# A change to a kernel

A Trainium2 kernel in raw Bass. Each change is traced through the code before it is run; then its result is given, and at the end why.

## The inputs

The reference program's inputs, by name, type and shape:

~~~text
x: float32 [16, 512, 512]
ctx_768: float32 [16, 120, 384]
g_xattn: float32 [1]
g_ffn: float32 [1]
L0_xattn_Wq: float32 [512, 512]
L0_xattn_bq: float32 [512]
L0_xattn_Wk: float32 [384, 512]
L0_xattn_bk: float32 [512]
L0_xattn_Wv: float32 [384, 512]
L0_xattn_bv: float32 [512]
L0_xattn_Wo: float32 [512, 512]
L0_xattn_bo: float32 [512]
L0_ffn_weight_q: int8 [512, 512]
L0_ffn_weight_scale: float32 [512]
L0_ffn_bias: float32 [512]
~~~

## The kernel

This version passes the check below. Parts that the changes do not touch are left out, as marked.

~~~python
from contextlib import ExitStack
import numpy as np
import concourse.bass as bass
from concourse import mybir
ALU = mybir.AluOpType
ACT = mybir.ActivationFunctionType
AX = mybir.AxisListType
F32 = mybir.dt.float32
F32R = mybir.dt.float32r
BF16 = mybir.dt.bfloat16
I8 = mybir.dt.int8
I32 = mybir.dt.int32
P = 128
HEADS = 16
DH = 32
ROWG = P // DH
BANK = 512
# ... lines 18 to 21 left out
def nth(n, per, k=0):
    return n * per + k + 1
def gated_layer(nc, x, x_t, ctx_t, consts_f32, consts_bf16, consts_pick, g_xattn, g_ffn, wq, bq, wk, bk, wv, bv, wo, bo,
                wq8, w_scale, w_bias, out):
    B, S, D = x.shape
    PAIRS, _, CT, KEYS2 = ctx_t.shape
    KEYS = KEYS2 // 2
    QT = S // P
    DT = D // P
    SCALE = float(DH) ** -0.5
    assert S == BANK and D == BANK and QT == 4 and DT == 4 and HEADS == DT * ROWG and B == 2 * PAIRS and B >= 4
    x_v = x.rearrange("b (t p) d -> b t p d", t=QT)
# ... lines 34 to 39 stand in the diff
        def ps(name, shape, dt=F32):
            return ctx.enter_context(nc.psum_tensor(name, shape, dt))
        def sem(name):
            return ctx.enter_context(nc.semaphore(name))
# ... lines 44 to 50 stand in the diff
        wv_hi, wv_lo = sb("wv_hi", [P, CT, D], F32R), sb("wv_lo", [P, CT, D], F32R)
        w8_b = sb("w8_b", [P, DT, D], BF16)
        bq_c, bk_c, bv_c = sb("bq_c", [P, DT]), sb("bk_c", [P, DT]), sb("bv_c", [P, DT])
# ... lines 54 to 56 left out
        x_in = sb("x_in", [P, 2, D])
        ln_stats, ln_mv = sb("ln_stats", [P, QT, 6]), sb("ln_mv", [P, QT, 2])
        ln_var, ln_rstd = sb("ln_var", [P, QT]), sb("ln_rstd", [P, QT])
        rstd_b = sb("rstd_b", [P, S])
        xt = sb("xt", [P, DT, S])
# ... lines 62 to 75 stand in the diff
        with nc.sbuf_tensor("u_tail", [P, CT, D], F32) as u_tail:
            pass
        o_hi0, o_lo0 = sb("o_hi0", [P, DT - 1, S], F32R), sb("o_lo0", [P, DT - 1, S], F32R)
        with nc.sbuf_tensor("wk_stage", [P, CT, D], F32) as wk_stage:
            pass
        o_hi1, o_lo1 = sb("o_hi1", [P, DT - 1, S], F32R), sb("o_lo1", [P, DT - 1, S], F32R)
        o_hi_end, o_lo_end = sb("o_hi_end", [P, S], F32R), sb("o_lo_end", [P, S], F32R)
# ... lines 83 to 93 left out
        scores = ps("scores", [P, ROWG, BANK])
        pv_ps, sum_ps = ps("pv_ps", [P, BANK]), ps("sum_ps", [P, BANK])
        bank_a, bank_b = ps("bank_a", [P, BANK]), ps("bank_b", [P, BANK])
        ident_landed, picks_landed = sem("ident_landed"), sem("picks_landed")
# ... lines 98 to 107 left out
        ident_ready, q0_scaled = sem("ident_ready"), sem("q0_scaled")
# ... lines 109 to 111 left out
        consts_ready, pick_ready, gates_ready = sem("consts_ready"), sem("pick_ready"), sem("gates_ready")
# ... lines 113 to 119 left out
        x_scaled, xt_hi_done, x_split = sem("x_scaled"), sem("xt_hi_done"), sem("x_split")
# ... lines 121 to 127 stand in the diff
        max_turned, max_copied = sem("max_turned"), sem("max_copied")
        s_done, p_ready, pv_done = sem("s_done"), sem("p_ready"), sem("pv_done")
# ... lines 130 to 145 left out
        block = ctx.enter_context(nc.Block())
        x0_stage = [x_in[:, 0], x_in[:, 1], on[:], u_sb[:]]
        wq_stage, wv_stage, wo_stage = probs, x1[1][:, 0:CT], x1[0]
        mean_of, rstd0, ident_stage = inv_sum[:, 0:P], inv_sum, rstd_b[:, 0:P]
# ... lines 150 to 163 stand in the diff
            return tile[:].rearrange("p c n -> p (c n)")
        LAST = B - 1
        cen_last = [probs[:, t] for t in range(QT)]
# ... lines 167 to 173 stand in the diff
            def load(landed, dst, src):
                sp.dma_start(dst, src).then_inc(landed, 16)
            def rows(w):
                return w.rearrange("(c p) n -> p c n", p=P)
            def load_x(n, t):
                if n == 1 and t >= 2:
                    load(x1st_landed[t - 2], cen[:, t - 2, 0:D], x_v[n, t])
                else:
                    sp.wait_ge(x_stats, nth(0, QT, t) if n == 1 else nth(n, QT, t) - 2)
                    load(x_landed[t % 2], x_in[:, t % 2], x_v[n, t])
            def load_xt(n):
                if n > 0:
                    sp.wait_ge(x_split, nth(n - 1, DT, 3))
                if n == 1:
                    sp.wait_ge(q_done, nth(0, DT, 0))
                load(xt_landed, xt[:], x_t[n])
            def store_rstd(n):
                sp.wait_ge(x_pool, nth(n, 2, 1))
                sp.dma_start(rstd_v[n % 2], ln_rstd[:]).then_inc(rstd_stored, 16)
            def load_rstd(n):
                sp.wait_ge(rstd_stored, 16 * (n - 1))
                sp.wait_ge(x_scaled, nth(n - 2, DT, 3))
                load(rstd_landed, rstd_b[:], rstd_rows[n % 2].partition_broadcast(P))
            def load_residual(n, t):
                if n > 1:
                    sp.wait_ge(out_stored[n % 2][t], 16 * (n // 2))
                if n == 0:
                    sp.wait_ge(wo_lo_done, 2)
                    sp.wait_ge(bv_ready, 1)
                load(r_landed[n % 2][t], x1_of(n)[:, t], x_v[n, t])
            def load_ctx(pair):
                if pair == 1:
                    sp.wait_ge(k_done, nth(0, DT, 3))
# ... lines 207 to 212 stand in the diff
            for c in range(DT):
                load(wq_landed[c], wq_stage[:, c], rows(wq)[:, c])
            load_ctx(0)
            load(wk_landed[0], wk_stage[:, :, 0:D // 2], rows(wk)[:, :, 0:D // 2])
            load(wk_landed[1], wk_stage[:, :, D // 2:D], rows(wk)[:, :, D // 2:D])
            load_xt(0)
            for t in range(QT):
# ... lines 220 to 226 stand in the diff
                load_x(1, t)
            load(wv_landed, wv_stage, rows(wv))
            load(wo_landed, wo_stage[:], rows(wo))
            load(bv_landed, bv_c[:], bv)
            load_xt(1)
            sp.wait_ge(x_stats, nth(0, QT, 3))
            load(rest_landed, u_sb[:].bitcast(I32), rows(wq8))
            load(rest_landed, gbo_r[:], bo.partition_broadcast(P))
# ... lines 235 to 243 stand in the diff
            load_x(3, 1)
            store_rstd(2)
# ... lines 246 to 270 stand in the diff
                load_residual(i, 2)
                if is_batch(f):
# ... lines 273 to 278 stand in the diff
                if is_batch(f):
# ... lines 280 to 286 left out
            for t in range(QT):
                sp.wait_ge(out_stored[0][t], 16 * (B // 2))
                sp.wait_ge(out_stored[1][t], 16 * (B // 2 - (t in ADDED_LAST)))
            sp.wait_ge(last_stored, 16 * len(ADDED_LAST))
        @block.tensor
        def _(pe):
# ... lines 293 to 324 left out
            def project_k(pair, j, bank):
                cols, half = slice(j * P, (j + 1) * P), slice(j % 2 * KEYS2, (j % 2 + 1) * KEYS2)
                pe.wait_ge(ctx_split, pair + 1)
# ... lines 328 to 338 left out
            def scores_by_query(n, j):
                pe.wait_ge(q_ready, nth(n, DT, j))
                pe.wait_ge(k_ready, nth(n // 2, DT, j))
# ... lines 342 to 368 stand in the diff
                if i > 0 or j > 0:
                    pe.wait_ge(o_norm, nth(i, DT, j) - 1)
                for r in range(ROWG):
                    ins = pe.matmul(sum_ps[STRIPS[r], :], ones_f[0:KEYS, :], probs[0:KEYS, r], start=True, stop=True)
                ins.then_inc(sum_done, 1)
                for r in range(ROWG):
# ... lines 375 to 429 left out
            def step(i):
# ... lines 431 to 433 left out
                pair = n // 2
# ... lines 435 to 629 left out
            pe.wait_ge(pick_ready, 1)
# ... lines 631 to 639 left out
        def _(act):
            def load(landed, dst, src):
                act.dma_start(dst, src).then_inc(landed, 16)
            def high_x(n, c):
# ... lines 644 to 648 left out
                act.activation(xt_hi[:, c], xt[:, c], ACT.Copy).then_inc(xt_hi_done, 1)
            def high_wq(c):
                act.wait_ge(wq_centred, c + 1)
                act.activation(wq_hi[:, c], wq_stage[:, c], ACT.Copy).then_inc(wq_hi_done, 1)
            def high_ctx(pair):
                act.wait_ge(ctx_landed, 16 * (pair + 1))
                if pair > 0:
                    act.wait_ge(v_done, nth(2 * pair - 1, 1))
                act.activation(flat(ctx_hi), flat(ctx_sb), ACT.Copy).then_inc(ctx_hi_done, 1)
            def bias_k(pair, j, bank):
                half = 0 if pair == 0 else j % 2
                act.wait_ge(k_done, nth(pair, DT, j if pair == 0 else j // 2 * 2 + 1))
# ... lines 661 to 687 stand in the diff
                    act.wait_ge(pv_done, nth(i, DT, j) - 1)
                act.activation(probs[0:KEYS], scores[0:KEYS], ACT.Exp, scale=SCALE).then_inc(p_ready, 1)
# ... lines 690 to 694 left out
            def invert_sums(i, j):
                act.wait_ge(log_done, nth(i, DT, j))
                act.activation(inv_sum[:], inv_sum[:], ACT.Exp, scale=-1.0).then_inc(inv_ready, 1)
            def high_o(i, j):
# ... lines 699 to 703 left out
                act.activation(o_hi[i % 2][j], on[:], ACT.Copy).then_inc(o_hi_done, 1)
            def centre(m, t):
# ... lines 706 to 708 left out
                act.activation(cen[:, t % 2, 0:D], x1_of(m)[:, t], ACT.Identity, scale=-1.0,
                               bias=x1_mv[:, t, 0:1]).then_inc(cen_ready, 1)
            def quant_round(m, t):
                act.wait_ge(q_steps, nth(m, 2, t // 2))
                act.activation(cen[:, t % 2, 0:D], cen[:, t % 2, 0:D], ACT.Identity, scale=q_rec[:, t:t + 1],
                               bias=magic[:]).then_inc(scaled, 1)
            def integers(m, t):
# ... lines 716 to 718 left out
                act.activation(z_b[t % 2][:], cen[:, t % 2, 0:D], ACT.Copy, bias=-MAGIC).then_inc(z_ready, 1)
            def centre_last(t):
                act.wait_ge(x1_mean, nth(LAST, QT, t))
                act.activation(cen_last[t], x1_of(LAST)[:, t], ACT.Identity, scale=-1.0,
                               bias=x1_mv[:, t, 0:1]).then_inc(cen_ready, 1)
            def round_last(t):
                act.wait_ge(last_steps, nth(t, 2, 1))
                act.activation(cen_last[t], cen_last[t], ACT.Identity, scale=q_rec[:, t:t + 1],
                               bias=magic[:]).then_inc(scaled, 1)
            def integers_last(t):
                act.wait_ge(scaled, nth(LAST, QT, t))
                act.activation(z_last[t], cen_last[t], ACT.Copy, bias=-MAGIC).then_inc(z_ready, 1)
            def copy_zt_own(m, h, bank):
                act.wait_ge(z_turned, nth(m, 2, h))
                act.activation(zt_own, bank[:].bitcast(BF16), ACT.Copy).then_inc(zt_ready, 1)
            def copy_zt_last(t, bank):
                act.wait_ge(last_turned, t + 1)
                act.activation(zt_last[t], bank[:].bitcast(BF16)[:, 0:D], ACT.Copy).then_inc(last_zt, 1)
            def copy_zt(m, h, bank):
# ... lines 738 to 740 left out
                act.activation(zt[:].rearrange("p t c s -> p (t c s)"), bank[:].bitcast(BF16), ACT.Copy).then_inc(zt_ready, 1)
            def step(i):
# ... lines 743 to 745 left out
                pair = n // 2
                exponentials(i, 0)
                if is_batch(e):
# ... lines 749 to 760 stand in the diff
                if values_next and i > 1:
# ... lines 762 to 771 left out
                if i == 0:
                    act.wait_ge(wo_gated, 1)
                    act.activation(flat(wo_hi), flat(wo_stage), ACT.Copy).then_inc(wo_hi_done, 1)
                if is_batch(e):
# ... lines 776 to 782 stand in the diff
                exponentials(i, 2)
# ... lines 784 to 786 left out
                    bias_q(b, 2, bank_a)
# ... lines 788 to 794 stand in the diff
                if i == 0:
                    bias_k(pair, 2, bank_a)
                    bias_k(pair, 3, bank_a)
# ... lines 798 to 801 left out
                exponentials(i, 3)
# ... lines 803 to 809 stand in the diff
                if is_batch(n):
# ... lines 811 to 820 left out
                if is_batch(b):
# ... lines 822 to 827 stand in the diff
                if values_next:
                    copy_v(n, bank_a)
                    if is_batch(n + 1):
                        high_ctx(pair + 1)
# ... lines 832 to 837 stand in the diff
                exponentials(i, 1)
# ... lines 839 to 845 stand in the diff
                log_sums(i, 1)
# ... lines 847 to 853 stand in the diff
                quant_round(m, 1)
# ... lines 855 to 870 left out
            def turns_and_layers():
# ... lines 872 to 887 left out
                copy_zt_last(3, scores[:, 0])
                for k, t in enumerate(ADDED_LAST):
# ... lines 890 to 895 stand in the diff
            for c in range(DT):
# ... lines 897 to 900 left out
            for c in range(DT):
                bias_k(0, c, scores[:, c])
            high_ctx(0)
            for c in range(CT):
                act.activation(wk_hi[:, c], wk_stage[:, c], ACT.Copy).then_inc(wk_hi_done, 1)
            act.wait_ge(rstd_spread, 1)
# ... lines 907 to 918 stand in the diff
            act.activation(gates[:], gates[:], ACT.Tanh).then_inc(gates_ready, 1)
            act.preload_act_table_set("natural_log_exp_and_others")
            bias_q0(2)
            split_high(0, 1)
            bias_q0(3)
            act.wait_ge(rstd_spread, 2)
            act.activation(rstd_b[:].rearrange("q (p t) -> q t p", t=QT), sum_ps[:].rearrange("q (t p) -> q t p", t=QT),
                           ACT.Copy).then_inc(rstd_copied, 1)
# ... lines 927 to 929 left out
            high_x(1, 1)
            copy_max(0, pv_ps)
# ... lines 932 to 937 stand in the diff
            last_step()
            turns_and_layers()
        @block.vector
        def _(dve):
            def x_statistics(n, t):
# ... lines 943 to 948 left out
                else:
                    dve.wait_ge(x_landed[t % 2], 16 if n == 1 else 16 * (2 * (n - 2) + t // 2 + 2))
                    tile = x_in[:, t % 2]
# ... lines 952 to 955 left out
                dve.bn_aggr(ln_mv[:, t], ln_stats[:, t]).then_inc(x_mean, 1)
# ... lines 957 to 963 stand in the diff
            def gate_rows():
                dve.wait_ge(rest_landed, 16 * REST)
                dve.tensor_scalar(gws_r[:], gws_r[:], gates[:, 1:2], -1.0 / Q_MAX, ALU.mult, ALU.mult)
                dve.tensor_scalar(gbias_r[:], gbias_r[:], gates[:, 1:2], None, ALU.mult)
# ... lines 968 to 971 left out
            def low_x(n, c):
                dve.wait_ge(xt_hi_done, nth(n, DT, c))
                dve.tensor_tensor(xt_lo[:, c], xt[:, c], xt_hi[:, c].bitcast(F32), ALU.subtract).then_inc(x_split, 1)
            def low_ctx(pair):
                dve.wait_ge(ctx_hi_done, pair + 1)
                dve.tensor_tensor(flat(ctx_lo), flat(ctx_sb), flat(ctx_hi).bitcast(F32), ALU.subtract).then_inc(ctx_split, 1)
            def maxima(n, j):
                if j == 0 and n > 0:
                    dve.wait_ge(max_split, nth(n - 1, 1))
                dve.wait_ge(a_done, nth(n, DT, j))
                dve.tensor_reduce(row_max[:].rearrange("p (t r) j -> p r t j", r=ROWG)[:, :, :, j],
                                  scores[:, :, 0:QT * KEYS].rearrange("p r (t k) -> p r t k", t=QT),
# ... lines 984 to 997 stand in the diff
                if i > 0 or j > 0:
                    dve.wait_ge(o_split, nth(i, DT, j) - 1)
                dve.tensor_tensor(on[:], pv_ps[:], inv_sum[:], ALU.mult).then_inc(o_norm, 1)
# ... lines 1001 to 1014 left out
            def quant_factors(m, h):
                two = slice(2 * h, 2 * h + 2)
                dve.wait_ge(amax_done, nth(m, QT, 2 * h + 1))
                for t in (2 * h, 2 * h + 1):
                    dve.tensor_scalar(q_unit[:, t:t + 1], q_amax[:, t:t + 1], 1.0 / Q_MAX, 1.0, ALU.mult,
                                      ALU.mult).then_inc(q_units, 1)
                dve.wait_ge(q_units, nth(m, QT, 2 * h + 1))
                dve.reciprocal(q_rec[:, two], q_unit[:, two]).then_inc(q_steps, 1)
            def low_o_last():
                dve.wait_ge(o_hi_done, nth(LAST, DT, DT - 1))
                dve.tensor_tensor(o_lo[LAST % 2][DT - 1], on[:], o_hi[LAST % 2][DT - 1].bitcast(F32),
                                  ALU.subtract).then_inc(o_last_split, 1)
# ... lines 1027 to 1030 left out
            def quant_factors_last(t):
# ... lines 1032 to 1034 left out
                dve.tensor_scalar(xs_last[:, one], q_amax[:, one], x1_rstd[:, one], Q_EPS, ALU.mult, ALU.max).then_inc(last_xs, 1)
# ... lines 1036 to 1038 left out
                dve.tensor_scalar(q_rec[:, one], rec_last[:, one], x1_rstd[:, one], Q_MAX, ALU.mult, ALU.mult).then_inc(last_steps, 1)
            def dequantise_own(m, t, bank):
# ... lines 1041 to 1046 left out
                dve.scalar_tensor_tensor(out=(u_last if m == LAST else u_own)[t], in0=bank[:], scalar=factors[:, t:t + 1], in1=gws_r[:],
                                         op0=ALU.mult, op1=ALU.mult).then_inc(u_ready, 1)
# ... lines 1049 to 1052 left out
            def dequantise(m, t, bank):
# ... lines 1054 to 1057 left out
                dve.scalar_tensor_tensor(out=u_sb[:], in0=bank[:], scalar=q_xs[:, t:t + 1], in1=gws_r[:],
                                         op0=ALU.mult, op1=ALU.mult).then_inc(u_ready, 1)
            def step(i):
                e, m, b, n, f = i - 2, i - 1, i + 1, i + 2, i + 3
                keys_next = is_batch(n) and n % 2 == 0
                pair = n // 2
# ... lines 1064 to 1073 left out
                if is_batch(b):
# ... lines 1075 to 1091 stand in the diff
                if i == 0:
# ... lines 1093 to 1096 left out
                if is_batch(m):
                    residual(m, 1, bank_b)
# ... lines 1099 to 1105 stand in the diff
                    quant_factors(m, 0)
# ... lines 1107 to 1117 left out
                    x1_statistics(m, 2)
# ... lines 1119 to 1125 stand in the diff
                if is_batch(b):
# ... lines 1127 to 1133 stand in the diff
                if is_batch(m):
                    residual(m, 3, bank_b)
                if is_batch(n):
                    low_x(n, 1)
                    low_x(n, 2)
# ... lines 1139 to 1146 stand in the diff
                    dve.tensor_copy(flat(w8_b), w8_stage).then_inc(rows_ready, 1)
# ... lines 1148 to 1165 stand in the diff
                residual(m, 2, bank_a)
# ... lines 1167 to 1206 left out
            dve.memset(mean_of, 1.0 / D).then_inc(consts_ready, 1)
# ... lines 1208 to 1213 stand in the diff
                x_statistics(0, t)
# ... lines 1215 to 1220 left out
            low_ctx(0)
# ... lines 1222 to 1242 stand in the diff
            for i in range(0, LAST):
# ... lines 1244 to 1246 left out
        @block.gpsimd
        def _(pool):
            def x_rstds(n):
# ... lines 1250 to 1254 left out
                pool.tensor_scalar(ln_var[:], ln_mv[:, :, 1], LN_EPS, 1.0, ALU.add, ALU.mult).then_inc(x_pool, 1)
                pool.wait_ge(x_pool, nth(n, 2, 0))
                pool.tensor_tensor(ln_rstd[:], ln_var[:], half_neg[:], ALU.pow).then_inc(x_pool, 1)
            def scale_x(n, c):
# ... lines 1259 to 1264 left out
                pool.tensor_tensor(by_tile, by_tile, rstd_b[:].rearrange("q (p t) -> q t p", t=QT),
                                   ALU.mult).then_inc(x_scaled, 1)
            def x1_deviations(m, h):
                two = slice(2 * h, 2 * h + 2)
                pool.wait_ge(x1_mean, nth(m, QT, 2 * h + 1))
                pool.tensor_scalar(x1_var[:, two], x1_mv[:, two, 1], LN_EPS, 1.0, ALU.add, ALU.mult).then_inc(x1_pool, 1)
# ... lines 1271 to 1273 left out
                pool.tensor_tensor(x1_std[:, two], x1_var[:, two], x1_rstd[:, two], ALU.mult).then_inc(x1_pool, 1)
# ... lines 1275 to 1277 left out
                pool.tensor_scalar(cen[:, :, D], x1_std[:, two], Q_EPS, 1.0, ALU.mult, ALU.mult).then_inc(x1_pool, 1)
# ... lines 1279 to 1398 left out
            for c in range(DT):
                pool.wait_ge(wq_hi_done, c + 1)
                pool.tensor_tensor(wq_lo[:, c], wq_stage[:, c], wq_hi[:, c].bitcast(F32), ALU.subtract).then_inc(wq_lo_done, 1)
            x_rstds(0)
            for c in range(CT):
                pool.wait_ge(wk_hi_done, c + 1)
                pool.tensor_tensor(wk_lo[:, c], wk_stage[:, c], wk_hi[:, c].bitcast(F32), ALU.subtract).then_inc(wk_lo_done, 1)
            for c in range(CT):
                pool.wait_ge(wv_hi_done, c + 1)
                pool.tensor_tensor(wv_lo[:, c], wv_stage[:, c], wv_hi[:, c].bitcast(F32), ALU.subtract).then_inc(wv_lo_done, 1)
# ... lines 1409 to 1415 left out
def kernel(x, ctx_768, g_xattn, g_ffn, L0_xattn_Wq, L0_xattn_bq, L0_xattn_Wk, L0_xattn_bk, L0_xattn_Wv, L0_xattn_bv,
# ... lines 1417 to 1420 left out
    def c(a):
        return np.ascontiguousarray(a)
    x, ctx_768 = np.asarray(x), np.asarray(ctx_768)
    B, KEYS, DC = ctx_768.shape
    DT = x.shape[2] // P
    ctx_t = c(ctx_768.reshape(B // 2, 2, KEYS, DC // P, P).transpose(0, 4, 3, 1, 2).reshape(B // 2, P, DC // P, 2 * KEYS))
    x_t = c(x.reshape(B, x.shape[1], DT, P).transpose(0, 3, 2, 1))
    def columns(v):
# ... lines 1429 to 1440 stand in the diff
    gated_layer(nc, **aps)
    r = run_bass_kernel_spmd(nc, [{f"in_{n}": a for n, a in arrays.items()}], core_ids=[0])
    return r.results[0]["out_x"]
~~~

## The check

Each version is built for the chip and then run in the instruction-level simulator with its race detector on. The run must end, and the outputs must be finite and agree with the reference within bounds. A version can fail by a data race, a semaphore race, a deadlock, NaN or inf, wrong values, a read of memory that it has not written, or a refusal by the build. The simulator fills memory that was never written with NaN and refuses most reads of bytes that still belong to an earlier tile.

## Change 1, to the kernel above

~~~diff
--- before.py
+++ after.py
@@ -34,6 +34,8 @@
     out_v = out.rearrange("b (t p) d -> b t p d", t=QT)
     rstd_rows = nc.dram_tensor("rstd_rows", (2, S), F32).ap()
     rstd_v = rstd_rows.rearrange("h (p t) -> h p t", t=QT)
+    q_rows = nc.dram_tensor("q_rows", (DT, 2, P, S), F32).ap()
+    k_rows = nc.dram_tensor("k_rows", (2, 2, DT, P, KEYS2), F32).ap()
     with ExitStack() as ctx:
         def sb(name, shape, dt=F32):
             return ctx.enter_context(nc.sbuf_tensor(name, shape, dt))
@@ -44,7 +46,7 @@
         ident_r = sb("ident_r", [P, P], F32R)
         ident_b = sb("ident_b", [P, P], BF16)
         ones_f = sb("ones_f", [P, DH])
-        picks, pick = sb("picks", [P, DT]), sb("pick", [P, DT], F32R)
+        picks = sb("picks", [P, HEADS])
         wq_hi, wq_lo = sb("wq_hi", [P, DT, D], F32R), sb("wq_lo", [P, DT, D], F32R)
         wo_hi, wo_lo = sb("wo_hi", [P, DT, D], F32R), sb("wo_lo", [P, DT, D], F32R)
         wk_hi, wk_lo = sb("wk_hi", [P, CT, D], F32R), sb("wk_lo", [P, CT, D], F32R)
@@ -62,14 +64,14 @@
         xt_hi, xt_lo = sb("xt_hi", [P, DT, S], F32R), sb("xt_lo", [P, DT, S], F32R)
         ctx_sb = sb("ctx_sb", [P, CT, KEYS2])
         ctx_hi, ctx_lo = sb("ctx_hi", [P, CT, KEYS2], F32R), sb("ctx_lo", [P, CT, KEYS2], F32R)
-        q_sb = sb("q_sb", [P, DT, S])
-        q_hi, q_lo = ([sb(f"q_{part}{i}", [P, S], F32R) for i in range(2)] for part in ("hi", "lo"))
-        k_hi, k_lo = ([sb(f"k_{part}{i}", [P, KEYS], F32R) for i in range(2)] for part in ("hi", "lo"))
+        q_sb = [sb(f"q_sb{i}", [P, S]) for i in range(2)]
+        q_parts, k_parts = sb("q_parts", [P, 2, S], F32R), sb("k_parts", [P, 2, KEYS2], F32R)
+        q_stack = [sb(f"q_stack{i}", [P, ROWG, S], F32R) for i in range(2)]
+        k_stack = sb("k_stack", [P, HEADS, KEYS], F32R)
         k_sb = [sb(f"k_sb{i}", [P, DT, KEYS2]) for i in range(2)]
         v_sb = [sb(f"v_sb{i}", [P, D]) for i in range(3)]
         row_max = sb("row_max", [P, QT * ROWG, DT])
-        max_sp = sb("max_sp", [P, QT * ROWG, DH], F32R)
-        max_t = sb("max_t", [P, S], F32R)
+        max_sp = sb("max_sp", [P, QT, P], F32R)
         probs = sb("probs", [P, ROWG, S])
         inv_sum = sb("inv_sum", [P, S])
         on = sb("on", [P, S])
@@ -121,7 +123,10 @@
         ctx_hi_done, ctx_split = sem("ctx_hi_done"), sem("ctx_split")
         k_done, k_ready = sem("k_done"), sem("k_ready")
         q_done, q_ready = sem("q_done"), sem("q_ready")
-        qk_hi_done, qk_split = sem("qk_hi_done"), sem("qk_split")
+        q_hi_done, q_split, k_hi_done, k_split = sem("q_hi_done"), sem("q_split"), sem("k_hi_done"), sem("k_split")
+        q_stored, q_stacked = sem("q_stored"), [sem(f"q_stacked{i}") for i in range(2)]
+        k_stored, k_stacked = [sem(f"k_stored{h}") for h in range(2)], [sem(f"k_stacked{h}") for h in range(2)]
+        max_spread = sem("max_spread")
         v_done, v_ready = sem("v_done"), sem("v_ready")
         a_done, max_done = sem("a_done"), sem("max_done")
         max_hi_done, max_split = sem("max_hi_done"), sem("max_split")
@@ -150,14 +155,23 @@
         w8_stage = u_sb[:].bitcast(I8)
         ADDED_LAST = (1, 2, 3)
         REST = 5
-        PAIR = 2 * DT
+        MAX_HI, MAX_LO = slice(P - 2 * HEADS, P - HEADS), slice(P - HEADS, P)
         STRIPS = [slice(r * DH, (r + 1) * DH) for r in range(ROWG)]
         def is_batch(n):
             return 0 <= n < B
+        def k_of(i):
+            return i // 2 * 2 + 2
         def keys_of(n):
             return slice((n % 2) * KEYS, (n % 2 + 1) * KEYS)
         def key_tiles(n):
             return n // 2, 2 * (n % 2), 2 * (n % 2) + 1
+        def q_of(n, j):
+            return u_tail[:, j - 1] if n == 0 and j >= 2 else q_sb[j % 2][:]
+        def k_parts_of(pair, j):
+            if pair > 0:
+                return k_parts[:]
+            tile = o_lo0[:, j] if j < DT - 1 else o_lo_end[:]
+            return tile[:, 0:2 * KEYS2].rearrange("p (h k) -> p h k", h=2)
         def x1_of(n):
             return x1[n % 2]
         def flat(tile):
@@ -167,7 +181,7 @@
         zt_own = flat(k_sb[1 - LAST // 2 % 2])[:, 0:D].bitcast(BF16)
         z_last = [xt[:, t // 2, (t % 2) * (D // 2):(t % 2 + 1) * (D // 2)].bitcast(BF16) for t in range(QT)]
         zt_last = [xt[:, 2 + t // 2, (t % 2) * (D // 2):(t % 2 + 1) * (D // 2)].bitcast(BF16) for t in range(QT)]
-        u_own = [q_sb[:, t] for t in range(QT)]
+        u_own = [q_sb[0][:], q_sb[1][:], x_in[:, 0], x_in[:, 1]]
         u_last = [u_tail[:, c] for c in range(CT)] + [rstd_b[:]]
         @block.sync
         def _(sp):
@@ -207,6 +221,38 @@
                 if pair > 0:
                     sp.wait_ge(ctx_split, pair)
                 load(ctx_landed, ctx_sb[:], ctx_t[pair])
+            def store_q(n, j):
+                sp.wait_ge(q_split, nth(n, DT, j))
+                if n > 0:
+                    sp.wait_ge(q_stacked[j % 2], 48 * nth(n - 1, 2, j // 2))
+                sp.dma_start(q_rows[j].rearrange("h p s -> p h s"), q_parts[:].bitcast(F32)).then_inc(q_stored, 16)
+            def stack_q(n, j):
+                sp.wait_ge(q_stored, 16 * nth(n, DT, j))
+                if n > 0 or j >= 2:
+                    sp.wait_ge(s_done, nth(n, DT, j) - 2)
+                for block, part in enumerate((0, 1, 0)):
+                    load(q_stacked[j % 2], q_stack[j % 2][STRIPS[block]].bitcast(F32),
+                         q_rows[j, part].rearrange("(r d) s -> d r s", d=DH))
+            def store_k(pair, j):
+                sp.wait_ge(k_split, nth(pair, DT, j))
+                if pair > 1:
+                    sp.wait_ge(k_stacked[j // 2], 48 * (2 * (pair - 1)))
+                sp.dma_start(k_rows[pair % 2, :, j].rearrange("h p k -> p h k"),
+                             k_parts_of(pair, j).bitcast(F32)).then_inc(k_stored[j // 2], 16)
+            def stack_k(n, h):
+                sp.wait_ge(k_stored[h], 16 * nth(n // 2, 2, 1))
+                if n > 0:
+                    sp.wait_ge(s_done, nth(n - 1, DT, 2 * h + 1))
+                heads = slice(h * HEADS // 2, (h + 1) * HEADS // 2)
+                for block, part in enumerate((0, 0, 1)):
+                    rows_of = k_rows[n // 2 % 2, part, 2 * h:2 * h + 2].rearrange("j (r d) k -> d (j r) k", d=DH)
+                    load(k_stacked[h], k_stack[STRIPS[block], heads].bitcast(F32), rows_of[:, :, keys_of(n)])
+            def spread_max(n):
+                sp.wait_ge(max_copied, nth(n, 1))
+                if n > 0:
+                    sp.wait_ge(s_done, nth(n - 1, DT, 3))
+                top = q_stack[0][STRIPS[3], 0:1].bitcast(F32)
+                load(max_spread, q_stack[1][STRIPS[3]].bitcast(F32), top.broadcast_to([DH, ROWG, S]))
             def store(n, t):
                 sp.wait_ge(out_ready, nth(n, QT, t))
                 sp.dma_start(out_v[n, t], x1_of(n)[:, t]).then_inc(out_stored[n % 2][t], 16)
@@ -220,7 +266,6 @@
                 load(x0_landed[t], x0_stage[t], x_v[0, t])
             load(bk_landed, bk_c[:], bk)
             load(bq_landed, bq_c[:], bq)
-            load(picks_landed, picks[:], consts_pick)
             load(gates_landed, gates[:, 0:1], g_xattn.partition_broadcast(P))
             load(gates_landed, gates[:, 1:2], g_ffn.partition_broadcast(P))
             for t in range(QT):
@@ -235,9 +280,18 @@
             load(rest_landed, gws_r[:], w_scale.partition_broadcast(P))
             load(rest_landed, gbias_r[:], w_bias.partition_broadcast(P))
             load(rest_landed, ident_b[:], consts_bf16)
+            for j in range(DT):
+                store_k(0, j)
+            store_q(0, 0)
+            stack_k(0, 0)
+            stack_k(0, 1)
+            stack_q(0, 0)
             load_x(2, 0)
             load_x(2, 1)
             load_ctx(1)
+            store_q(0, 1)
+            stack_q(0, 1)
+            store_q(0, 2)
             load_x(2, 2)
             load_x(2, 3)
             load_x(3, 0)
@@ -246,25 +300,44 @@
             load_rstd(2)
             load_xt(2)
             def step(i):
-                e, n, f = i - 2, i + 2, i + 3
+                e, b, n, f = i - 2, i + 1, i + 2, i + 3
+                spread_max(i)
                 if is_batch(e):
                     store(e, 0)
                 if is_batch(f):
                     load_x(f, 2)
+                if i > 0:
+                    store_q(i, 2)
+                stack_q(i, 2)
                 if is_batch(e):
                     store(e, 1)
                 if i > 0:
                     load_residual(i, 0)
+                store_q(i, 3)
                 if is_batch(f):
                     load_x(f, 3)
                 if i > 0:
                     load_residual(i, 1)
+                if is_batch(b):
+                    stack_k(b, 0)
+                stack_q(i, 3)
+                if is_batch(k_of(i)):
+                    store_k(k_of(i) // 2, 2 * (i % 2))
                 if is_batch(e):
                     store(e, 2)
+                if is_batch(b):
+                    store_q(b, 0)
                 if is_batch(f + 1):
                     load_x(f + 1, 0)
+                if is_batch(k_of(i)):
+                    store_k(k_of(i) // 2, 2 * (i % 2) + 1)
+                if is_batch(b):
+                    stack_q(b, 0)
                 if is_batch(e):
                     store(e, 3)
+                if is_batch(b):
+                    stack_k(b, 1)
+                    store_q(b, 1)
                 if i == 0:
                     load_residual(i, 0)
                     load_residual(i, 1)
@@ -273,6 +346,8 @@
                     store_rstd(f)
                 if is_batch(f + 1):
                     load_x(f + 1, 1)
+                if is_batch(b):
+                    stack_q(b, 1)
                 load_residual(i, 3)
                 if is_batch(n) and n % 2 == 0 and n // 2 + 1 < PAIRS:
                     load_ctx(n // 2 + 1)
@@ -342,27 +417,23 @@
                 for t in range(QT):
                     for r in range(ROWG):
                         ins = pe.matmul(scores[:, r, t * KEYS:(t + 1) * KEYS],
-                                        q_sb[STRIPS[r], j, t * P:(t + 1) * P],
+                                        q_of(n, j)[STRIPS[r], t * P:(t + 1) * P],
                                         k_sb[n // 2 % 2][STRIPS[r], j, keys_of(n)], start=True, stop=True)
                 ins.then_inc(a_done, 1)
             def turn_max(n, bank):
                 pe.wait_ge(max_split, nth(n, 1))
                 for t in range(QT):
-                    ins = pe.matmul(bank[:, t * P:(t + 1) * P], max_sp[:, t * ROWG:(t + 1) * ROWG].rearrange("p r c -> p (r c)"),
-                                    ident_r[:], start=True, stop=True)
+                    ins = pe.matmul(bank[:, t * P:(t + 1) * P], max_sp[:, t], ident_r[:], start=True, stop=True)
                 ins.then_inc(max_turned, 1)
             def scores_by_key(i, j):
-                pe.wait_ge(qk_split, nth(i, 2 * DT, 2 * j + 1))
-                q, k = (q_hi[j % 2], q_lo[j % 2]), (k_hi[j % 2], k_lo[j % 2])
-                for p, (a, b) in enumerate(((0, 0), (0, 1), (1, 0))):
-                    for r in range(ROWG):
-                        pe.matmul(scores[0:KEYS, r], k[a][STRIPS[r]], q[b][STRIPS[r]], start=p == 0, stop=False)
+                pe.wait_ge(q_stacked[j % 2], 48 * nth(i, 2, j // 2))
+                pe.wait_ge(k_stacked[j // 2], 48 * nth(i, 1))
                 if j == 0:
                     pe.wait_ge(max_copied, nth(i, 1))
+                if j == 1:
+                    pe.wait_ge(max_spread, 16 * nth(i, 1))
                 for r in range(ROWG):
-                    rows = slice(r * DH, r * DH + PAIR)
-                    ins = pe.matmul(scores[0:KEYS, r], pick[rows, j:j + 1].broadcast_to([PAIR, KEYS]), max_t[rows],
-                                    start=False, stop=True)
+                    ins = pe.matmul(scores[0:KEYS, r], k_stack[:, j * ROWG + r], q_stack[j % 2][:, r], start=True, stop=True)
                 ins.then_inc(s_done, 1)
             def attend(i, j):
                 pe.wait_ge(p_ready, nth(i, DT, j))
@@ -661,27 +732,33 @@
                 act.activation(k_sb[pair % 2][:, j], bank[:, half * KEYS2:(half + 1) * KEYS2], ACT.Identity,
                                bias=bk_c[:, j:j + 1]).then_inc(k_ready, 1)
             def bias_q(n, j, bank):
+                act.wait_ge(q_split, nth(n, DT, j) - 2)
                 act.wait_ge(q_done, nth(n, DT, j))
-                act.activation(q_sb[:, j], bank[:], ACT.Identity, bias=bq_c[:, j:j + 1]).then_inc(q_ready, 1)
+                act.activation(q_of(n, j), bank[:], ACT.Identity, bias=bq_c[:, j:j + 1]).then_inc(q_ready, 1)
             def bias_q0(j):
                 act.wait_ge(q0_scaled, j + 1)
-                act.activation(q_sb[:, j], q_sb[:, j], ACT.Identity, bias=bq_c[:, j:j + 1]).then_inc(q_ready, 1)
-            def split_high(i, j):
-                act.wait_ge(q_ready, nth(i, DT, j))
-                act.wait_ge(k_ready, nth(i // 2, DT, j))
-                if i > 0 or j >= 2:
-                    act.wait_ge(s_done, nth(i, DT, j) - 2)
-                act.activation(q_hi[j % 2][:], q_sb[:, j], ACT.Copy).then_inc(qk_hi_done, 1)
-                act.activation(k_hi[j % 2][:], k_sb[i // 2 % 2][:, j, keys_of(i)], ACT.Copy).then_inc(qk_hi_done, 1)
+                act.activation(q_of(0, j), q_of(0, j), ACT.Identity, bias=bq_c[:, j:j + 1]).then_inc(q_ready, 1)
+            def split_high(n, j):
+                act.wait_ge(q_ready, nth(n, DT, j))
+                if n > 0 or j > 0:
+                    act.wait_ge(q_stored, 16 * (nth(n, DT, j) - 1))
+                act.activation(q_parts[:, 0], q_of(n, j), ACT.Copy).then_inc(q_hi_done, 1)
+            def split_high_k(pair, j):
+                act.wait_ge(k_ready, nth(pair, DT, j))
+                if pair > 0:
+                    act.wait_ge(k_stored[(j - 1) // 2 % 2], 16 * (2 * pair + (j > 0) * (1 + (j == 2))))
+                act.activation(k_parts_of(pair, j)[:, 0], k_sb[pair % 2][:, j], ACT.Copy).then_inc(k_hi_done, 1)
             def copy_v(n, bank):
                 act.wait_ge(v_done, nth(n, 1))
                 act.activation(v_sb[n % 3][0:KEYS], bank[0:KEYS], ACT.Copy).then_inc(v_ready, 1)
             def high_max(n):
                 act.wait_ge(max_done, nth(n, DT, 3))
-                act.activation(max_sp[:, :, 0:DT], row_max[:], ACT.Copy).then_inc(max_hi_done, 1)
+                act.activation(max_sp[:, :, MAX_HI], row_max[:].rearrange("p (t r) j -> p t (r j)", r=ROWG),
+                               ACT.Copy).then_inc(max_hi_done, 1)
             def copy_max(n, bank):
                 act.wait_ge(max_turned, nth(n, 1))
-                act.activation(max_t[:], bank[:], ACT.Copy).then_inc(max_copied, 1)
+                act.activation(q_stack[0][STRIPS[3]], bank[STRIPS[3]].unsqueeze(1).broadcast_to([DH, ROWG, S]),
+                               ACT.Copy).then_inc(max_copied, 1)
             def exponentials(i, j):
                 act.wait_ge(s_done, nth(i, DT, j))
                 if i > 0 or j > 0:
@@ -749,12 +826,12 @@
                     centre(e, 3)
                 if is_batch(b):
                     bias_q(b, 0, bank_b)
-                split_high(i, 2)
                 log_sums(i, 0)
                 invert_sums(i, 0)
                 if is_batch(e):
                     quant_round(e, 2)
                     quant_round(e, 3)
+                split_high(i, 3)
                 if keys_next:
                     bias_k(pair, 0, bank_b)
                     bias_k(pair, 1, bank_b)
@@ -776,7 +853,10 @@
                     copy_zt(e, 1, bank_a)
                 log_sums(i, 1)
                 invert_sums(i, 1)
-                split_high(i, 3)
+                if is_batch(b):
+                    split_high(b, 0)
+                if is_batch(k_of(i)):
+                    split_high_k(k_of(i) // 2, 2 * (i % 2))
                 if i == 0:
                     copy_v(2, bank_a)
                 high_o(i, 1)
@@ -788,7 +868,9 @@
                 log_sums(i, 2)
                 invert_sums(i, 2)
                 if is_batch(b):
-                    split_high(b, 0)
+                    split_high(b, 1)
+                if is_batch(k_of(i)):
+                    split_high_k(k_of(i) // 2, 2 * (i % 2) + 1)
                 if is_batch(m):
                     quant_round(m, 0)
                     quant_round(m, 1)
@@ -803,7 +885,6 @@
                 if is_batch(m):
                     centre(m, 2)
                 if is_batch(b):
-                    split_high(b, 1)
                     bias_q(b, 3, bank_b)
                 if is_batch(m):
                     copy_zt(m, 0, bank_a)
@@ -822,6 +903,8 @@
                     copy_max(b, sum_ps)
                 if is_batch(n):
                     high_x(n, 3)
+                if is_batch(b):
+                    split_high(b, 2)
                 if keys_next and i > 0:
                     bias_k(pair, 2, bank_a)
                     bias_k(pair, 3, bank_a)
@@ -832,6 +915,7 @@
             def last_step():
                 i, m, e = LAST, LAST - 1, LAST - 2
                 exponentials(i, 0)
+                split_high(i, 3)
                 centre(e, 3)
                 log_sums(i, 0)
                 invert_sums(i, 0)
@@ -839,7 +923,6 @@
                 quant_round(e, 2)
                 quant_round(e, 3)
                 high_o(i, 0)
-                split_high(i, 2)
                 integers(e, 2)
                 integers(e, 3)
                 centre(m, 0)
@@ -847,7 +930,6 @@
                 invert_sums(i, 1)
                 exponentials(i, 2)
                 copy_zt(e, 1, bank_b)
-                split_high(i, 3)
                 centre(m, 1)
                 high_o(i, 1)
                 quant_round(m, 0)
@@ -890,6 +972,7 @@
                     act.wait_ge(last_out, k + 1)
                     act.dma_start(out_v[LAST, t], x1_of(LAST)[:, t]).then_inc(last_stored, 16)
             load(ident_landed, ident_stage, consts_f32)
+            load(picks_landed, picks[:], consts_pick)
             act.preload_act_table_set("natural_log_exp_and_others")
             act.wait_ge(ident_landed, 16)
             act.activation(ident_r[:], ident_stage, ACT.Copy).then_inc(ident_ready, 1)
@@ -907,12 +990,12 @@
             act.activation(rstd0[:], sum_ps[:], ACT.Copy).then_inc(rstd0_copied, 1)
             act.wait_ge(bq_landed, 16)
             bias_q0(0)
-            act.wait_ge(picks_landed, 16)
-            act.activation(pick[:], picks[:], ACT.Copy, scale=-1.0).then_inc(pick_ready, 1)
             act.wait_ge(wv_landed, 16)
             act.activation(wv_hi[:, 0], wv_stage[:, 0], ACT.Copy).then_inc(wv_hi_done, 1)
             bias_q0(1)
             split_high(0, 0)
+            for j in range(DT):
+                split_high_k(0, j)
             for c in range(1, CT):
                 act.activation(wv_hi[:, c], wv_stage[:, c], ACT.Copy).then_inc(wv_hi_done, 1)
             act.wait_ge(gates_landed, 32)
@@ -932,6 +1015,7 @@
             high_x(1, 2)
             copy_v(1, bank_b)
             high_x(1, 3)
+            split_high(0, 2)
             high_ctx(1)
             for i in range(0, LAST):
                 step(i)
@@ -957,7 +1041,7 @@
             def scale_q0(j, bank):
                 dve.wait_ge(rstd0_copied, 1)
                 dve.wait_ge(q_done, nth(0, DT, j))
-                dve.tensor_tensor(q_sb[:, j], bank[:], rstd0[:], ALU.mult).then_inc(q0_scaled, 1)
+                dve.tensor_tensor(q_of(0, j), bank[:], rstd0[:], ALU.mult).then_inc(q0_scaled, 1)
             def centre_wq(c):
                 dve.wait_ge(wq_mean, 1)
                 dve.tensor_tensor(wq_stage[:, c], wq_stage[:, c], pv_ps[:], ALU.subtract).then_inc(wq_centred, 1)
@@ -984,14 +1068,16 @@
                                   AX.X, ALU.max).then_inc(max_done, 1)
             def low_max(n):
                 dve.wait_ge(max_hi_done, nth(n, 1))
-                dve.tensor_tensor(max_sp[:, :, DT:PAIR], row_max[:], max_sp[:, :, 0:DT].bitcast(F32),
-                                  ALU.subtract).then_inc(max_split, 1)
-            def split_low(i, j):
-                dve.wait_ge(qk_hi_done, nth(i, 2 * DT, 2 * j))
-                dve.tensor_tensor(q_lo[j % 2][:], q_sb[:, j], q_hi[j % 2][:].bitcast(F32), ALU.subtract).then_inc(qk_split, 1)
-                dve.wait_ge(qk_hi_done, nth(i, 2 * DT, 2 * j + 1))
-                dve.tensor_tensor(k_lo[j % 2][:], k_sb[i // 2 % 2][:, j, keys_of(i)], k_hi[j % 2][:].bitcast(F32),
-                                  ALU.subtract).then_inc(qk_split, 1)
+                dve.tensor_tensor(max_sp[:, :, MAX_LO], row_max[:].rearrange("p (t r) j -> p t (r j)", r=ROWG),
+                                  max_sp[:, :, MAX_HI].bitcast(F32), ALU.subtract).then_inc(max_split, 1)
+            def split_low(n, j):
+                dve.wait_ge(q_hi_done, nth(n, DT, j))
+                dve.tensor_tensor(q_parts[:, 1], q_of(n, j), q_parts[:, 0].bitcast(F32), ALU.subtract).then_inc(q_split, 1)
+            def split_low_k(pair, j):
+                dve.wait_ge(k_hi_done, nth(pair, DT, j))
+                parts = k_parts_of(pair, j)
+                dve.tensor_tensor(parts[:, 1], k_sb[pair % 2][:, j], parts[:, 0].bitcast(F32),
+                                  ALU.subtract).then_inc(k_split, 1)
             def normalise_o(i, j):
                 dve.wait_ge(inv_ready, nth(i, DT, j))
                 dve.wait_ge(pv_done, nth(i, DT, j))
@@ -1075,17 +1161,17 @@
                     maxima(b, 0)
                 normalise_o(i, 0)
                 if i == 0:
-                    split_low(i, 2)
+                    split_low(i, 3)
                     x_statistics(2, 2)
                     x_statistics(2, 3)
                 if is_batch(m):
                     residual(m, 0, bank_a)
                 if is_batch(m):
                     x1_statistics(m, 0)
+                if i > 0:
+                    split_low(i, 3)
                 if i > 0 and is_batch(f):
                     x_statistics(f, 1)
-                if i > 0:
-                    split_low(i, 2)
                 if is_batch(b):
                     maxima(b, 1)
                 normalise_o(i, 1)
@@ -1099,7 +1185,10 @@
                     x1_statistics(m, 1)
                 if i > 0 and is_batch(f):
                     x_statistics(f, 2)
-                split_low(i, 3)
+                if is_batch(b):
+                    split_low(b, 0)
+                if is_batch(k_of(i)):
+                    split_low_k(k_of(i) // 2, 2 * (i % 2))
                 if is_batch(m):
                     quant_max(m, 0)
                     quant_max(m, 1)
@@ -1119,7 +1208,10 @@
                 if is_batch(f):
                     x_statistics(f, 3)
                 if is_batch(b):
-                    split_low(b, 0)
+                    split_low(b, 1)
+                if is_batch(k_of(i)):
+                    split_low_k(k_of(i) // 2, 2 * (i % 2) + 1)
+                if is_batch(b):
                     maxima(b, 3)
                 if is_batch(m):
                     dequantise(m, 0, bank_a)
@@ -1127,7 +1219,6 @@
                     low_max(b)
                 normalise_o(i, 3)
                 if i == 0:
-                    split_low(b, 1)
                     fold_rows(bank_b)
                 if is_batch(n):
                     low_x(n, 0)
@@ -1139,8 +1230,8 @@
                     low_x(n, 3)
                 if is_batch(m):
                     x1_statistics(m, 3)
-                if i > 0:
-                    split_low(b, 1)
+                if is_batch(b):
+                    split_low(b, 2)
                 if i == LAST - 1:
                     dequantise(m, 1, bank_a)
                 if i == 0:
@@ -1148,18 +1239,17 @@
                     dve.wait_ge(rows_ready, 1)
             def last_step():
                 i, m, e = LAST, LAST - 1, LAST - 2
+                split_low(i, 3)
                 quant_max(e, 2)
                 quant_max(e, 3)
                 quant_factors(e, 1)
                 normalise_o(i, 0)
                 residual(m, 0, bank_b)
                 x1_statistics(m, 0)
-                split_low(i, 2)
                 residual(m, 1, bank_a)
                 x1_statistics(m, 1)
                 normalise_o(i, 1)
                 quant_max(m, 0)
-                split_low(i, 3)
                 dequantise(e, 2, bank_b)
                 quant_max(m, 1)
                 quant_factors(m, 0)
@@ -1208,6 +1298,9 @@
             dve.memset(ones_f[:], 1.0).then_inc(consts_ready, 1)
             dve.memset(max_sp[:].bitcast(F32), 0.0).then_inc(consts_ready, 1)
             dve.memset(magic[:], MAGIC).then_inc(consts_ready, 1)
+            dve.wait_ge(picks_landed, 16)
+            dve.tensor_scalar(k_stack[STRIPS[3]], picks[STRIPS[3]].unsqueeze(2).broadcast_to([DH, HEADS, KEYS]), -1.0, None,
+                              ALU.mult).then_inc(pick_ready, 1)
             for c in range(DT):
                 centre_wq(c)
             for t in range(QT):
@@ -1222,21 +1315,24 @@
             maxima(0, 0)
             x_statistics(1, 2)
             scale_q0(2, bank_a)
+            split_low(0, 0)
+            for j in range(DT):
+                split_low_k(0, j)
             maxima(0, 1)
-            split_low(0, 0)
             x_statistics(1, 3)
             scale_q0(3, bank_b)
             maxima(0, 2)
             maxima(0, 3)
             low_max(0)
+            split_low(0, 1)
             low_x(1, 0)
             low_x(1, 1)
             low_x(1, 2)
             low_x(1, 3)
-            split_low(0, 1)
             low_ctx(1)
             x_statistics(2, 0)
             x_statistics(2, 1)
+            split_low(0, 2)
             dve.wait_ge(gates_ready, 1)
             dve.wait_ge(wo_landed, 16)
             dve.tensor_scalar(flat(wo_stage), flat(wo_stage), gates[:, 0:1], None, ALU.mult).then_inc(wo_gated, 1)
@@ -1429,12 +1525,12 @@
         return c(np.asarray(v).reshape(-1, P).T)
     arrays = dict(
         x=c(x), x_t=x_t, ctx_t=ctx_t, consts_f32=np.eye(P, dtype=np.float32), consts_bf16=np.eye(P, dtype=ml_dtypes.bfloat16),
-        consts_pick=np.tile(np.eye(DT, dtype=np.float32), (P // DT, 1)),
+        consts_pick=c(np.tile(np.eye(P // 8).reshape(ROWG, DT, ROWG, DT).transpose(0, 1, 3, 2).reshape(P // 8, P // 8), (8, 1)).astype(np.float32)),
         g_xattn=c(g_xattn), g_ffn=c(g_ffn), wq=c(L0_xattn_Wq), bq=columns(L0_xattn_bq), wk=c(L0_xattn_Wk),
         bk=columns(L0_xattn_bk), wv=c(L0_xattn_Wv), bv=columns(L0_xattn_bv), wo=c(L0_xattn_Wo), bo=c(L0_xattn_bo),
         wq8=c(np.asarray(L0_ffn_weight_q).T).view(np.int32),
         w_scale=c(L0_ffn_weight_scale), w_bias=c(L0_ffn_bias))
-    nc = bacc.Bacc("TRN2", target_bir_lowering=False, num_devices=1)
+    nc = bacc.Bacc("TRN2", target_bir_lowering=False, num_devices=1, dynamic_dma_scratch_size=1024)
     aps = {n: nc.dram_tensor(f"in_{n}", a.shape, mybir.dt.from_np(a.dtype), kind="ExternalInput").ap()
            for n, a in arrays.items()}
     aps["out"] = nc.dram_tensor("out_x", x.shape, F32, kind="ExternalOutput").ap()
~~~

### Trace

1. Hunks in order.
- Two DRAM scratch tensors: `q_rows`, `k_rows`.
- `picks` widens and `pick` goes. `q_sb` shrinks to two tiles. `q_parts`, `k_parts`, `q_stack`, `k_stack` appear. `max_sp` becomes `[P, QT, P]`, and `max_t` goes.
- Twelve semaphores replace two. The helpers `k_of`, `q_of`, `k_parts_of` are new, and `u_own` moves.
- SP gains `store_q`, `stack_q`, `store_k`, `stack_k`, `spread_max` and their places.
- PE: one 128-row matmul per head.
- ACT and DVE: the splits are moved, plus `split_high_k`/`split_low_k`. `copy_max` writes strip 3, and DVE fills the pick rows.
- Host: a new `consts_pick`, and a DMA scratch of 1024.

2. Does the stacked product equal the old one? q blocks use parts (0,1,0) and k blocks (0,0,1), giving khi·qhi + khi·qlo + klo·qhi. Strip 3 adds -pick·max. `max_sp` columns 96..111 hold hi and 112..127 hold lo, at index r*4+j. The host eye(16), transposed (0,1,3,2), puts a one at row r*4+j, column j*4+r. `k_stack[:, j * ROWG + r]` reads that column. Row 96 is a multiple of 16, so the tiling aligns, and both 16-row halves hit. The values match.

3. Shapes. `"(r d) s -> d r s"` gives [32,4,512], as does `q_stack[..][STRIPS[block]]`. For k, j stride is P*KEYS2 and r stride is 32*KEYS2 with four r, so (j r) merges. Heads h*8..h*8+7 are tiles 2h and 2h+1. The SBUF side takes partitions from dim 0 only, as the Trainium skill on SBUF requires. `copy_max` reads PSUM 96..127 on ACT, which is allowed. The pick fill is SBUF to SBUF on DVE, both starting at 96.

4. Can a count on `q_stacked` be met by the wrong DMAs? Three loads give 48. For j=2, `stack_q` waits for s_done 4n+1, and PE reached that only after the previous 48 arrived. For j=0 the wait is 4n-1, which is s(n-1,2). The groups never overlap, and only full totals are waited on. `q_stored` is serial: `split_high` waits for all earlier stores, and a store needs its split.

5. `k_stored`: pair 0 has j=0,1 in flight together, but the only wait is 32. For pair 1, j=0 waits k_stored[1]>=32, j=1 waits k_stored[0]>=48, j=2 waits k_stored[0]>=64, j=3 waits k_stored[1]>=48. Each is exactly the previous store from `k_parts`. `store_k(2, j)` waits for k_stacked 96, meaning batches 0 and 1 have been read. This is sound.

6. DRAM reuse of `q_rows[j]`: `store_q(n,j)` waits `48 * nth(n - 1, 2, j // 2)`, the complete last read. Readers wait for the full store semaphore, which the Trainium skill on DMA makes the proof of landing.

7. Does `bias_q` overwrite a q still being read? It waits q_split for (n,j-2), and at j=0 the value is 4n-1, (n-1,2). The PE reader a(n,j-2) is not named. PE's order is left out; `q_done` of the later projection, and s_done before `bias_q(b, 2, bank_a)`, lie behind it if a(b,0) was issued first. The alternating use of `scores` points that way. No printed line contradicts it.

8. Aliases. `q_of(0,2)`, `q_of(0,3)` are `u_tail[:,1]`, `[:,2]`, over o_hi0. The o_hi writer for j=1 follows o_norm(0,1), and DVE runs `split_low(0,2)` and `split_low(0,3)` before `normalise_o(i, 1)`. The k parts of pair 0 sit in o_lo0 and o_lo_end. An o_lo write for j needs s(0,j), which needs k_stacked[j//2], which needs both stores of that half. Closed.

9. `u_own[1]` is q_sb[1], last read by `split_low(LAST,3)`, first in DVE's last step. `x_in` has no loads left then.

10. Strip 3 of q_stack[0]: `copy_max(b)` follows `exponentials(i,3)`, hence s(i,2). The spread DMA reading it finished before s(i,1), by `pe.wait_ge(max_spread, ...)`. The spread destination waits s(n-1,3). Strips 0..2 are disjoint from it.

11. Deadlock at the start. ACT's `split_high(0,1)` needs q_stored 16. SP's `store_q(0,0)` follows four `store_k`, which need k_split 4. ACT does all four highs before that point, and DVE does the lows right after `split_low(0,0)`. `split_high(0,2)` needs `store_q(0,1)`. Ahead of that, `load_x(2,0)` needs x_stats 7 and `load_x(2,1)` needs 8, both given before DVE's split_low(0,1). The wait inside `split_low(0,2)` is for ACT's high, and on ACT `high_ctx(1)` comes behind that high.

12. SP then meets `load_x(3, 0)`, needing x_stats 11, stats(2,2) in DVE step 0. Before it stand maxima(1,0), normalise_o(0,0) and split_low(0,3). `bias_q(1,0)` needs q_split 3, given. `split_high(0,3)` needs q_stored 48, from `store_q(0,2)`, already issued. But `spread_max(0)` comes only after this wait and after `store_rstd(2)`. So is s(0,1) ahead of a(1,0) on PE, or ahead of x_rstds(2) on Pool? Those orders are left out. DVE's order, maxima(b,0) ahead of normalise_o(i,0), suits a(b,0) first. This stays open but unlikely.

13. Middle step i=2. SP: spread_max(2), store(0,0), store_q(2,2), stack_q(2,2) after s(2,0), then store_q(2,3). `load_x(5,3)` waits for stats(5,1), after split_low(2,3). `stack_k(3,0)` waits s(2,1), whose spread is issued. `bias_q(3,2)` waits q_split(3,0), with `split_high(b,0)` earlier on ACT. `bias_q(3,3)` waits q_split(3,1). That high is earlier and needs `store_q(3,0)` behind store(0,2), whose producer lines are partly hidden. No printed cycle.

14. Last step: `split_high(LAST,3)` waits for `store_q(LAST,2)`, whose split was done in step LAST-1. `store_q(LAST,3)` and `stack_q(LAST,3)` carry no batch guard.

15. Space: q_sb, q_hi/lo and max_t drop 14 KiB; q_parts and q_stack add 20 KiB. k_stack adds 64*KEYS bytes, at most 8 KiB. The scratch cut from 16 KiB frees 15 KiB, more than the growth. The total is not printed.

16. DMA writes into F32R tiles go through `bitcast(F32)`, and the data were rounded by the ACT/DVE parts. The Trainium skill does not say whether a build check tracks this.

17. Weighing: no printed fault. The riskiest new access is the spread into `q_stack[1]`, closed by `sp.wait_ge(s_done, nth(n - 1, DT, 3))` and `max_spread`. The residual risk is a queue cycle around `spread_max(0)`. A pass is forecast.

Verdict before the run: it passes the check (chance of passing: 71 in 100).

### Result

The version passed the check.

## Why change 1 passed

A near version failed with a semaphore race:

~~~text
SemaphoreRace: SP (I-97) waits for semaphore $184 k_stored >= 32, which can be met by SP (I-87) (incremented it to 16), SP (I-89) (incremented it to 32) and also by SP (I-91) (incremented it to 48), SP (I-93) (incremented it to 64): on hardware the wait may pass after either.
~~~

From that version to this one:

~~~diff
--- before.py
+++ after.py
@@ -126,5 +126,5 @@
         q_hi_done, q_split, k_hi_done, k_split = sem("q_hi_done"), sem("q_split"), sem("k_hi_done"), sem("k_split")
         q_stored, q_stacked = sem("q_stored"), [sem(f"q_stacked{i}") for i in range(2)]
-        k_stored, k_stacked = sem("k_stored"), [sem(f"k_stacked{h}") for h in range(2)]
+        k_stored, k_stacked = [sem(f"k_stored{h}") for h in range(2)], [sem(f"k_stacked{h}") for h in range(2)]
         max_spread = sem("max_spread")
         v_done, v_ready = sem("v_done"), sem("v_ready")
@@ -239,7 +239,7 @@
                     sp.wait_ge(k_stacked[j // 2], 48 * (2 * (pair - 1)))
                 sp.dma_start(k_rows[pair % 2, :, j].rearrange("h p k -> p h k"),
-                             k_parts_of(pair, j).bitcast(F32)).then_inc(k_stored, 16)
+                             k_parts_of(pair, j).bitcast(F32)).then_inc(k_stored[j // 2], 16)
             def stack_k(n, h):
-                sp.wait_ge(k_stored, 16 * nth(n // 2, DT, 2 * h + 1))
+                sp.wait_ge(k_stored[h], 16 * nth(n // 2, 2, 1))
                 if n > 0:
                     sp.wait_ge(s_done, nth(n - 1, DT, 2 * h + 1))
@@ -747,5 +747,5 @@
                 act.wait_ge(k_ready, nth(pair, DT, j))
                 if pair > 0:
-                    act.wait_ge(k_stored, 16 * (nth(pair, DT, j) - 1))
+                    act.wait_ge(k_stored[(j - 1) // 2 % 2], 16 * (2 * pair + (j > 0) * (1 + (j == 2))))
                 act.activation(k_parts_of(pair, j)[:, 0], k_sb[pair % 2][:, j], ACT.Copy).then_inc(k_hi_done, 1)
             def copy_v(n, bank):
@@ -1015,6 +1015,6 @@
             high_x(1, 2)
             copy_v(1, bank_b)
+            high_x(1, 3)
             split_high(0, 2)
-            high_x(1, 3)
             high_ctx(1)
             for i in range(0, LAST):
@@ -1325,9 +1325,9 @@
             maxima(0, 3)
             low_max(0)
+            split_low(0, 1)
             low_x(1, 0)
             low_x(1, 1)
             low_x(1, 2)
             low_x(1, 3)
-            split_low(0, 1)
             low_ctx(1)
             x_statistics(2, 0)
~~~

The likeliest place to break is the opening run on SP: `store_k(0, j)` issues four stores with no wait between them for an earlier store to land, then `stack_k(0, 0)` must know that tiles 0 and 1 are in `k_rows`. The DMA page of the Trainium skill says DMAs in flight on one semaphore can fill each other's counts, since up to 16 engines finish independently.

The near version had one `k_stored`. Its message shows this: the wait for 32 can be met by the increments to 16 and 32, but also by those to 48 and 64. The four incrementing instructions are likely the four `store_k(0, j)`, and the waiter `stack_k(0, 0)`.

Here `.then_inc(k_stored[j // 2], 16)` gives each half two stores, and `sp.wait_ge(k_stored[h], 16 * nth(n // 2, 2, 1))` asks for 32, the whole of what was issued on it. For pair 1 it asks for 64. The intermediate value 48 on each half is waited on only by `split_high_k`. The next store on that half cannot yet be issued then, because it needs a split that follows the wait: 48 gates j=1 on half 0 and j=3 on half 1.

The message and the skill page agree on the rule.

The trace in hindsight. The forecast was right. Step 5 decided it: it took the pair 0 wait of 32 as the full count of a half and recounted pair 1 as 32, 48, 64 and 48, which the code confirms. Step 4 did the same for `q_stacked` and `q_stored`. One phrase in step 5 is loose: the wait of 32 for pair 1, j=0 is for the store of pair 0, j=3, which reads `o_lo_end` and not `k_parts`; the counts stand. Steps 7 and 12 rested on left-out PE and Pool order, and step 13 on partly hidden producers. The pass settles for the check the cycle feared around `spread_max(0)`, the order of `bias_q` against the PE reads, the space question of step 15 and the build doubt on `bitcast(F32)` in step 16. None of it was run on a chip.

To carry over. Where a change issues several DMAs on one semaphore without waiting between them, check that each wait counts every increment that is ordered neither after the wait nor after the increments it counts; a wait for the first few needs a semaphore of its own, unless the later ones are ordered in one of these ways.
